# A change to a kernel

A Trainium2 kernel in Tile for eight cores. Each change is traced through the code before it is run; then its result is given, and at the end why.

## The inputs

From the reference program:

~~~python
kernel_name = 'mk_rec_standalone_d1_rec_r8_3a41ec'
~~~

The reference program's inputs, by name, type and shape, before any split over the cores:

~~~text
r_x: bfloat16 [512, 32, 128]
r_noise: bfloat16 [512, 32, 8]
L0_rec_ln1_w: bfloat16 [128]
L0_rec_ln1_b: bfloat16 [128]
L0_rec_ln2_w: bfloat16 [128]
L0_rec_ln2_b: bfloat16 [128]
L0_rec_Wq: bfloat16 [4, 128, 32]
L0_rec_Wk: bfloat16 [4, 128, 32]
L0_rec_Wv: bfloat16 [4, 128, 32]
L0_rec_Wo: bfloat16 [128, 128]
L0_rec_bo: bfloat16 [128]
L0_rec_Wr: bfloat16 [128, 8]
L0_rec_br: bfloat16 [8]
L0_rec_Wn: bfloat16 [128, 8]
L0_rec_bn: bfloat16 [8]
L0_rec_Wsk: bfloat16 [128, 1]
L0_rec_bsk: bfloat16 [1]
L0_rec_W1: bfloat16 [8, 128, 512]
L0_rec_b1: bfloat16 [8, 512]
L0_rec_W2: bfloat16 [8, 512, 128]
L0_rec_b2: bfloat16 [8, 128]
~~~

## The kernel

This version passes the check below.

~~~python
from concourse import mybir, bass
from concourse.kernels.custom_comms.mesh import tile_mesh_allgather_device
dt = mybir.dt
A = mybir.AluOpType
F = mybir.ActivationFunctionType
AX = mybir.AxisListType
BF, FP = dt.bfloat16, dt.float32
SH = ("core_a", "core_b", "hbm")
NW = 4
EPS = 1e-5
CAP = 192
NS = 8 * CAP
HC = NS // 2
H16, I32, U16 = dt.float16, dt.int32, dt.uint16
SCALE = 128.0 ** -0.5
def input_shard_spec():
    return {"r_x": (SH, None, None), "r_noise": (SH, None, None)}
def kernel(tc, ins, outs):
    nc = tc.nc
    L = lambda n: ins["L0_rec_" + n][:]
    with tc.tile_pool(name="const", bufs=1) as cp, \
         tc.tile_pool(name="work", bufs=2) as wp, \
         tc.tile_pool(name="psA", bufs=1, space=bass.MemoryType.PSUM) as psA, \
         tc.tile_pool(name="psB", bufs=4, space=bass.MemoryType.PSUM) as psB:
        nc.scalar.preload_act_table_set("natural_log_exp_and_others")
        x = cp.tile([128, NW, 4, 128], BF, name="x")
        xs = ins["r_x"].rearrange("b t c -> (b t) c").rearrange("(w p i) c -> p w i c", w=NW, p=128)
        for w in range(NW):
            nc.sync.dma_start(out=x[:, w], in_=xs[:, w])
        Wq = cp.tile([128, 4, 32], BF, name="Wq")
        Wk = cp.tile([128, 4, 32], BF, name="Wk")
        Wv = cp.tile([128, 4, 32], BF, name="Wv")
        for t, n in ((Wq, "Wq"), (Wk, "Wk"), (Wv, "Wv")):
            nc.scalar.dma_start(out=t[:], in_=L(n).rearrange("h c s -> c h s"))
        vec = cp.tile([128, 4], BF, name="vec")
        for j, n in enumerate(("ln1_w", "ln1_b", "ln2_w", "ln2_b")):
            nc.scalar.dma_start(out=vec[:, j:j + 1], in_=L(n).rearrange("(c o) -> c o", o=1))
        Wo = cp.tile([128, 128], BF, name="Wo")
        nc.scalar.dma_start(out=Wo[:], in_=L("Wo"))
        Wr = cp.tile([128, 17], BF, name="Wr")
        nc.scalar.dma_start(out=Wr[:, 0:8], in_=L("Wr"))
        nc.scalar.dma_start(out=Wr[:, 8:16], in_=L("Wn"))
        nc.scalar.dma_start(out=Wr[:, 16:17], in_=L("Wsk"))
        rows = cp.tile([1, 128 + 17], BF, name="rows")
        row = lambda n: L(n).rearrange("(o c) -> o c", o=1)
        nc.scalar.dma_start(out=rows[:, 0:128], in_=row("bo"))
        nc.scalar.dma_start(out=rows[:, 128:136], in_=row("br"))
        nc.scalar.dma_start(out=rows[:, 136:144], in_=row("bn"))
        nc.scalar.dma_start(out=rows[:, 144:145], in_=row("bsk"))
        noi = cp.tile([128, NW, 4, 8], BF, name="noi")
        nc.sync.dma_start(out=noi[:], in_=ins["r_noise"].rearrange("b t e -> (b t) e").rearrange("(w p i) e -> p w i e", w=NW, p=128))
        W1 = cp.tile([128, 8, 512], BF, name="W1")
        W2 = cp.tile([128, 8, 4, 128], BF, name="W2")
        nc.sync.dma_start(out=W1[:], in_=L("W1").rearrange("e c f -> c e f"))
        nc.sync.dma_start(out=W2[:], in_=L("W2").rearrange("e (k p) c -> p e k c", p=128))
        b1 = cp.tile([128, 8, 4], BF, name="b1")
        b2r = cp.tile([1, 8 * 128], BF, name="b2r")
        nc.sync.dma_start(out=b1[:], in_=L("b1").rearrange("e (k p) -> p e k", p=128), allow_slow_non_contiguous=True)
        nc.sync.dma_start(out=b2r[:], in_=L("b2").rearrange("(o e) c -> o (e c)", o=1))
        b2 = cp.tile([128, 8], BF, name="b2")
        nc.sync.dma_start(out=b2[:], in_=L("b2").rearrange("e c -> c e"), allow_slow_non_contiguous=True)
        b2f = cp.tile([128, 8], FP, name="b2f")
        nc.vector.tensor_copy(b2f[:], b2[:])
        vecf = cp.tile([128, 4], FP, name="vecf")
        nc.vector.tensor_copy(vecf[:], vec[:])
        b1f = cp.tile([128, 8, 4], FP, name="b1f")
        nc.vector.tensor_copy(b1f[:], b1[:])
        epst = cp.tile([128, 1], FP, name="epst")
        nc.gpsimd.memset(epst[:], EPS)
        ones = cp.tile([128, 128], BF, name="ones")
        nc.gpsimd.memset(ones[:], 1.0)
        ident = cp.tile([128, 128], BF, name="ident")
        nc.gpsimd.affine_select(out=ident[:], in_=ones[:], pattern=[[-1, 128]], compare_op=A.is_equal, fill=0.0, base=0, channel_multiplier=1)
        zer = cp.tile([128, 128], BF, name="zer")
        nc.gpsimd.memset(zer[:], 0.0)
        mask = cp.tile([128, 4, 32], BF, name="mask")
        for b in range(4):
            nc.gpsimd.affine_select(out=mask[b * 32:(b + 1) * 32], in_=zer[b * 32:(b + 1) * 32].rearrange("p (j k) -> p j k", j=4),
                                    pattern=[[0, 4], [-1, 32]], compare_op=A.is_ge, fill=-1e30, base=0, channel_multiplier=1)
        on16 = cp.tile([128, 128], H16, name="on16")
        nc.gpsimd.memset(on16[:], 1.0)
        id16 = ident
        tri = cp.tile([128, 128], BF, name="tri")
        nc.gpsimd.affine_select(out=tri[:], in_=ones[:], pattern=[[1, 128]], compare_op=A.is_gt, fill=0.0, base=0, channel_multiplier=-1)
        ioq = cp.tile([128, NS // 16], H16, name="ioq")
        nc.gpsimd.iota(ioq[:], [[1, NS // 16]], base=1, channel_multiplier=0, allow_small_or_imprecise_dtypes=True)
        ior = cp.tile([128, 16], H16, name="ior")
        nc.gpsimd.iota(ior[:], [[1, 16]], base=0, channel_multiplier=0, allow_small_or_imprecise_dtypes=True)
        tokc = cp.tile([128, 2, 4], H16, name="tokc")
        nc.gpsimd.iota(tokc[:], [[0, 2], [128, 4]], base=0, channel_multiplier=1, allow_small_or_imprecise_dtypes=True)
        ebase = cp.tile([128, 8], FP, name="ebase")
        nc.gpsimd.iota(ebase[:], [[CAP, 8]], base=16, channel_multiplier=0, allow_small_or_imprecise_dtypes=True)
        pidx = cp.tile([128, 1], I32, name="pidx")
        nc.gpsimd.iota(pidx[:], [[0, 1]], base=0, channel_multiplier=1)
        pr_i = cp.tile([128, 2], I32, name="pr_i")
        nc.vector.tensor_scalar(out=pr_i[:, 0:1], in0=pidx[:], scalar1=15, scalar2=None, op0=A.bitwise_and)
        nc.vector.tensor_scalar(out=pr_i[:, 1:2], in0=pidx[:], scalar1=4, scalar2=None, op0=A.logical_shift_right)
        pr_f = cp.tile([128, 2], FP, name="pr_f")
        nc.vector.tensor_copy(pr_f[:], pr_i[:])
        rep16 = cp.tile([128, 8, 16], H16, name="rep16")
        nc.vector.tensor_scalar(out=rep16[:], in0=ior[:].unsqueeze(1).broadcast_to([128, 8, 16]), scalar1=pr_f[:, 0:1], scalar2=None, op0=A.is_equal)
        bmask = cp.tile([128, 8], H16, name="bmask")
        nc.vector.tensor_scalar(out=bmask[:], in0=ior[:, 0:8], scalar1=pr_f[:, 1:2], scalar2=None, op0=A.is_equal)
        Mall = cp.tile([128, NW, 5, 8], BF, name="Mall")
        nc.gpsimd.memset(Mall[:], 0.0)
        Rall = cp.tile([128, NW, 5, 8], FP, name="Rall")
        x1all = cp.tile([128, NW, 4, 128], FP, name="x1all")
        nxall = cp.tile([128, NW, 512], BF, name="nxall")
        gall = cp.tile([128, NW, 2, 4], FP, name="gall")
        gov = cp.tile([128, NW, 2, 4], FP, name="gov")
        eall = cp.tile([128, NW, 2, 4, 8], FP, name="eall")
        mine = cp.tile([128, NW * 512], BF, name="mine")
        def layernorm(src, dst):
            st = wp.tile([128, 4, 6], FP, name="st")
            mv = wp.tile([128, 4, 2], FP, name="mv")
            for i in range(4):
                nc.vector.bn_stats(out=st[:, i], in_=src[:, i])
            for i in range(4):
                nc.vector.bn_aggr(out=mv[:, i], in_=st[:, i])
            rs = wp.tile([128, 4], FP, name="rs")
            nc.scalar.activation(rs[:], mv[:, :, 1], F.Ln, bias=epst[:])
            nc.scalar.activation(rs[:], rs[:], F.Exp, scale=-0.5)
            for i in range(4):
                nc.vector.tensor_scalar(out=dst[:, i], in0=src[:, i], scalar1=mv[:, i, 0:1], scalar2=rs[:, i:i + 1], op0=A.subtract, op1=A.mult)
        def transp(src, out, wcol, bcol, perm):
            p = psB.tile([128, 1024], BF, name="mmp")
            for i in range(4):
                nc.tensor.transpose(out=p[:, i * 128:(i + 1) * 128], in_=src[:, i], identity=ident[:])
            o = out.rearrange("c (q i) -> c i q", i=4) if perm else out.rearrange("c (i q) -> c i q", i=4)
            nc.scalar.activation(o, p[:, 0:512].rearrange("c (i q) -> c i q", i=4), F.Identity, bias=vecf[:, bcol:bcol + 1], scale=vecf[:, wcol:wcol + 1])
        def pre(w):
            ln = wp.tile([128, 4, 128], BF, name="ln")
            layernorm(x[:, w], ln)
            hT = wp.tile([128, 512], BF, name="hT")
            transp(ln, hT[:], 0, 1, True)
            qk = []
            for t, n in ((Wq, "qT"), (Wk, "kT")):
                p = psB.tile([128, 512], FP, name="mmp")
                nc.tensor.matmul(p[:], lhsT=t[:].rearrange("c h s -> c (h s)"), rhs=hT[:], start=True, stop=True)
                s = wp.tile([128, 512], BF, name=n)
                nc.scalar.activation(s[:], p[:], F.Copy)
                qk.append(s)
            qT, kT = qk
            pv = psB.tile([128, 512], FP, name="mmp")[:].rearrange("p (i c) -> p i c", i=4)
            for j in range(4):
                nc.tensor.matmul(pv[:, j], lhsT=hT[:, j * 128:(j + 1) * 128], rhs=Wv[:].rearrange("c h s -> c (h s)"), start=True, stop=True)
            v = wp.tile([128, 4, 128], BF, name="v")
            nc.scalar.activation(v[:], pv, F.Copy)
            sc = psA.tile([128, 4, 512], FP, name="att")
            for h in range(4):
                nc.tensor.matmul(sc[:, h, 0:128], lhsT=ident[:], rhs=mask[:].rearrange("p j k -> p (j k)"), start=True, stop=False, skip_group_check=True)
            for j in range(4):
                for b in range(4):
                    for h in range(4):
                        c = j * 128 + b * 32
                        nc.tensor.matmul(sc[b * 32:(b + 1) * 32, h, j * 32:(j + 1) * 32], lhsT=qT[h * 32:(h + 1) * 32, c:c + 32],
                                         rhs=kT[h * 32:(h + 1) * 32, c:c + 32], start=False, stop=True, skip_group_check=True, tile_position=(h * 32, b * 32))
            scv = sc[:, :, 0:128].rearrange("p h (j k) -> p h j k", j=4)
            mx = wp.tile([128, 4, 4], FP, name="mx")
            nc.vector.tensor_reduce(out=mx[:], in_=scv, axis=AX.X, op=A.max)
            dlt = wp.tile([128, 4, 4, 32], FP, name="dlt")
            nc.vector.tensor_tensor(out=dlt[:], in0=scv, in1=mx[:].unsqueeze(3).broadcast_to([128, 4, 4, 32]), op=A.subtract)
            pe = wp.tile([128, 4, 4, 32], BF, name="pe")
            nc.scalar.activation(pe[:], dlt[:], F.Exp, scale=SCALE)
            sm = wp.tile([128, 4, 4], FP, name="sm")
            nc.vector.tensor_reduce(out=sm[:], in_=pe[:], axis=AX.X, op=A.add)
            rc = wp.tile([128, 4, 4], BF, name="rc")
            with nc.allow_low_precision("softmax normaliser"):
                nc.vector.reciprocal(rc[:], sm[:])
            pn = wp.tile([128, 4, 4, 32], BF, name="pn")
            nc.gpsimd.tensor_tensor(out=pn[:], in0=pe[:], in1=rc[:].unsqueeze(3).broadcast_to([128, 4, 4, 32]), op=A.mult)
            pT = wp.tile([128, 4, 4, 32], BF, name="pT")
            nc.vector.transpose(out=pT[:].rearrange("p h j q -> p (h j q)"), in_=pn[:].rearrange("p h j q -> p (h j q)"))
            av = psA.tile([128, 4, 512], FP, name="att")
            for j in range(4):
                for h in range(4):
                    for b in range(4):
                        nc.tensor.matmul(av[h * 32:(h + 1) * 32, b, j * 32:(j + 1) * 32], lhsT=v[b * 32:(b + 1) * 32, j, h * 32:(h + 1) * 32],
                                         rhs=pT[b * 32:(b + 1) * 32, h, j], start=True, stop=True, skip_group_check=True, tile_position=(b * 32, h * 32))
            aT = wp.tile([128, 512], BF, name="aT")
            nc.scalar.activation(aT[:].rearrange("c (j b q) -> c b j q", j=4, b=4), av[:, :, 0:128].rearrange("c b (j q) -> c b j q", j=4), F.Copy)
            px = psB.tile([128, 512], FP, name="mmp")[:].rearrange("p (i c) -> p i c", i=4)
            nc.tensor.matmul(px, lhsT=ident[:], rhs=x[:, w], start=True, stop=False, skip_group_check=True)
            for i in range(4):
                nc.tensor.matmul(px[:, i], lhsT=ones[0:1, :], rhs=rows[:, 0:128], start=False, stop=False, skip_group_check=True)
                nc.tensor.matmul(px[:, i], lhsT=aT[:].rearrange("c (q i) -> c i q", i=4)[:, i], rhs=Wo[:], start=False, stop=True, skip_group_check=True)
            x1 = x1all[:, w]
            nc.scalar.activation(x1, px, F.Copy)
            ln2 = wp.tile([128, 4, 128], BF, name="ln")
            layernorm(x1, ln2)
            nxT = nxall[:, w]
            transp(ln2, nxT, 2, 3, False)
            pr = psB.tile([128, 512], FP, name="mmp")[:].rearrange("p (i c) -> p i c", i=4)
            for i in range(4):
                nc.tensor.matmul(pr[:, i, 0:17], lhsT=ones[0:1, :], rhs=rows[:, 128:145], start=True, stop=False, skip_group_check=True)
                nc.tensor.matmul(pr[:, i, 0:17], lhsT=nxT[:, i * 128:(i + 1) * 128], rhs=Wr[:], start=False, stop=True, skip_group_check=True)
            rt = wp.tile([128, 4, 17], FP, name="rt")
            nc.vector.tensor_copy(rt[:], pr[:, :, 0:17])
            t1 = wp.tile([128, 4, 8], FP, name="t1")
            nc.scalar.activation(t1[:], rt[:, :, 8:16], F.Abs)
            nc.scalar.activation(t1[:], t1[:], F.Exp, scale=-1.0)
            nc.scalar.activation(t1[:], t1[:], F.Ln, bias=1.0)
            ny = wp.tile([128, 4, 8], FP, name="ny")
            nc.vector.scalar_tensor_tensor(out=ny[:], in0=rt[:, :, 8:16], scalar=0.0, in1=t1[:], op0=A.max, op1=A.add)
            nc.vector.tensor_tensor(out=ny[:], in0=ny[:], in1=noi[:, w], op=A.mult)
            nc.vector.tensor_tensor(out=ny[:], in0=ny[:], in1=rt[:, :, 0:8], op=A.add)
            m1 = wp.tile([128, 4], FP, name="m1")
            m2 = wp.tile([128, 4], FP, name="m2")
            bc = lambda t: t[:].unsqueeze(2).broadcast_to([128, 4, 8])
            nc.vector.tensor_reduce(out=m1[:], in_=ny[:], axis=AX.X, op=A.max)
            E = eall[:, w]
            nc.vector.tensor_tensor(out=E[:, 0], in0=ny[:], in1=bc(m1), op=A.is_ge)
            nk = wp.tile([128, 4, 8], FP, name="nk")
            nc.vector.scalar_tensor_tensor(out=nk[:], in0=E[:, 0], scalar=-1e30, in1=ny[:], op0=A.mult, op1=A.add)
            nc.vector.tensor_reduce(out=m2[:], in_=nk[:], axis=AX.X, op=A.max)
            nc.vector.tensor_tensor(out=E[:, 1], in0=nk[:], in1=bc(m2), op=A.is_ge)
            ns = wp.tile([128, 4], FP, name="ns")
            nc.vector.tensor_scalar(out=ns[:], in0=rt[:, :, 16], scalar1=0.0, scalar2=None, op0=A.is_le)
            g = wp.tile([128, 2, 4], FP, name="g")
            d = wp.tile([128, 4], FP, name="d")
            nc.vector.tensor_tensor(out=d[:], in0=m2[:], in1=m1[:], op=A.subtract)
            nc.scalar.activation(d[:], d[:], F.Exp)
            s1 = wp.tile([128, 4], FP, name="s1")
            nc.vector.tensor_scalar(out=s1[:], in0=d[:], scalar1=1.0, scalar2=None, op0=A.add)
            nc.vector.reciprocal(s1[:], s1[:])
            nc.vector.tensor_tensor(out=g[:, 0], in0=ns[:], in1=s1[:], op=A.mult)
            nc.vector.tensor_tensor(out=g[:, 1], in0=g[:, 0], in1=d[:], op=A.mult)
            En = wp.tile([128, 2, 4, 8], FP, name="En")
            nc.vector.tensor_tensor(out=En[:], in0=E, in1=ns[:].unsqueeze(1).unsqueeze(3).broadcast_to([128, 2, 4, 8]), op=A.mult)
            nc.vector.tensor_tensor(out=Mall[:, w, 0:4], in0=En[:, 0], in1=En[:, 1], op=A.add)
            pk = psB.tile([128, 512], FP, name="mmp")
            pkv = pk[:, 0:40].rearrange("p (i e) -> p i e", i=5)
            nc.tensor.matmul(pkv, lhsT=tri[:], rhs=Mall[:, w], start=True, stop=False, skip_group_check=True)
            for i in range(4):
                nc.tensor.matmul(pkv[:, i + 1:5], lhsT=ones[:], rhs=Mall[:, w, i:i + 1].broadcast_to([128, 4 - i, 8]), start=False, stop=(i == 3), skip_group_check=True)
            R = Rall[:, w]
            nc.vector.tensor_copy(R, pkv)
            T = wp.tile([128, 4, 8], FP, name="T")
            nc.vector.tensor_tensor(out=T[:], in0=R[:, 0:4], in1=ebase[:].unsqueeze(1).broadcast_to([128, 4, 8]), op=A.add)
            nc.vector.scalar_tensor_tensor(out=T[:], in0=R[:, 0:4], scalar=float(CAP), in1=T[:], op0=A.is_lt, op1=A.mult)
            nc.vector.tensor_tensor(out=En[:], in0=En[:], in1=T[:].unsqueeze(1).broadcast_to([128, 2, 4, 8]), op=A.mult)
            sl = wp.tile([128, 2, 4], FP, name="sl")
            nc.vector.tensor_reduce(out=sl[:], in_=En[:], axis=AX.X, op=A.add)
            nc.vector.scalar_tensor_tensor(out=gall[:, w], in0=sl[:], scalar=0.0, in1=g[:], op0=A.is_gt, op1=A.mult)
            nc.vector.tensor_tensor(out=gov[:, w], in0=g[:], in1=gall[:, w], op=A.subtract)
            si = wp.tile([128, 2, 4], I32, name="si")
            nc.vector.tensor_copy(si[:], sl[:])
            qi = wp.tile([128, 2, 4], I32, name="qi")
            nc.vector.tensor_scalar(out=qi[:], in0=si[:], scalar1=4, scalar2=None, op0=A.logical_shift_right)
            nc.vector.tensor_scalar(out=si[:], in0=si[:], scalar1=15, scalar2=None, op0=A.bitwise_and)
            qf = wp.tile([128, 2, 4], H16, name="qf")
            rf = wp.tile([128, 2, 4], H16, name="rf")
            nc.vector.tensor_copy(qf[:], qi[:])
            nc.vector.tensor_copy(rf[:], si[:])
            Oq = wp.tile([128, 2, 4, NS // 16], H16, name="Oq")
            shp = [128, 2, 4, NS // 16]
            nc.vector.tensor_tensor(out=Oq[:], in0=ioq[:].unsqueeze(1).unsqueeze(1).broadcast_to(shp), in1=qf[:].unsqueeze(3).broadcast_to(shp), op=A.is_equal)
            Or = wp.tile([128, 2, 4, 16], H16, name="Or")
            shp = [128, 2, 4, 16]
            nc.vector.tensor_tensor(out=Or[:], in0=ior[:].unsqueeze(1).unsqueeze(1).broadcast_to(shp), in1=rf[:].unsqueeze(3).broadcast_to(shp), op=A.is_equal)
            Ow = wp.tile([128, 8, 8, 16], H16, name="Ow")
            shp = [128, 8, 8, 16]
            nc.vector.tensor_tensor(out=Ow[:], in0=Or[:].rearrange("p k i r -> p (k i) r").unsqueeze(2).broadcast_to(shp),
                                    in1=tokc[:].rearrange("p k i -> p (k i)").unsqueeze(2).unsqueeze(3).broadcast_to(shp), op=A.mult)
            slg = wp.tile([128, 2, 4], H16, name="slg")
            nc.vector.tensor_scalar(out=slg[:], in0=sl[:], scalar1=-16.0, scalar2=0.0, op0=A.add, op1=A.max)
            sb = wp.tile([128, 2, 4, 8], H16, name="sb")
            nc.vector.tensor_tensor(out=sb[:], in0=slg[:].unsqueeze(3).broadcast_to([128, 2, 4, 8]), in1=bmask[:].unsqueeze(1).unsqueeze(1).broadcast_to([128, 2, 4, 8]), op=A.mult)
            pi = psB.tile([128, 512], FP, name="mmp")
            rpl = rep16[:].rearrange("p a b -> p (a b)")
            nc.tensor.matmul(pi[:, 96:160], lhsT=rpl, rhs=sb[:].rearrange("p k i g -> p (k i g)"), start=True, stop=True, skip_group_check=True)
            for k in range(2):
                for i in range(4):
                    nc.tensor.matmul(pi[:, 0:NS // 16], lhsT=Ow[:, k * 4 + i].rearrange("p a b -> p (a b)"), rhs=Oq[:, k, i], start=(k + i == 0), stop=(k + i == 4), skip_group_check=True)
            ix = wp.tile([128, 176], U16, name="ix", bufs=4)
            nc.vector.memset(ix[:, 160:176], 0)
            nc.vector.tensor_copy(ix[:, 0:160], pi[:, 0:160])
            return ix
        def ffn(w, ix):
            xg = wp.tile([128, 2, HC], BF, name="xg")
            for k in range(2):
                nc.gpsimd.indirect_copy(xg[:, k].unsqueeze(2), nxall[:, w].unsqueeze(2), ix[:, k * HC // 16:(k + 1) * HC // 16], i_know_this_is_slow=True)
            y = wp.tile([128, NS], BF, name="y", bufs=4)
            for e in range(8):
                hh = wp.tile([128, 4, CAP], BF, name="hh")
                for k in range(4):
                    if k % 2 == 0:
                        p = psB.tile([128, 512], FP, name="mmp")
                    ps = p[:, k % 2 * 256:k % 2 * 256 + CAP]
                    nc.tensor.matmul(ps, lhsT=W1[:, e, k * 128:(k + 1) * 128], rhs=xg[:, e // 4, e % 4 * CAP:(e % 4 + 1) * CAP], start=True, stop=True, skip_group_check=True)
                    if k % 2:
                        nc.vector.tensor_scalar(out=hh[:, k], in0=ps, scalar1=b1f[:, e, k:k + 1], scalar2=0.0, op0=A.add, op1=A.max)
                    else:
                        nc.scalar.activation(hh[:, k], ps, F.Relu, bias=b1f[:, e, k:k + 1])
                py = psB.tile([128, 512], FP, name="mmp")
                for k in range(4):
                    nc.tensor.matmul(py[:, 0:CAP], lhsT=W2[:, e, k], rhs=hh[:, k], start=(k == 0), stop=(k == 3), skip_group_check=True)
                nc.scalar.activation(y[:, e * CAP:(e + 1) * CAP], py[:, 0:CAP], F.Identity, bias=b2f[:, e:e + 1])
            return y
        def combine(w, ix, y):
            yg = wp.tile([128, 2, 516], BF, name="yg")
            ov = mine[:].rearrange("p (w i c) -> p w i c", w=NW, i=4)
            for k in range(2):
                nc.gpsimd.indirect_copy(yg[:, k].unsqueeze(2), y[:].unsqueeze(2), ix[:, 96 + k * 32:96 + k * 32 + 33], i_know_this_is_slow=True)
                p = psB.tile([128, 1024], BF, name="mmp")
                for i in range(4):
                    nc.tensor.transpose(out=p[:, i * 128:(i + 1) * 128], in_=yg[:, k, i * 128:(i + 1) * 128], identity=ident[:])
                for i in range(4):
                    nc.vector.scalar_tensor_tensor(out=(x1all[:, w, i] if k == 0 else ov[:, w, i]), in0=p[:, i * 128:(i + 1) * 128], scalar=gall[:, w, k, i:i + 1], in1=x1all[:, w, i], op0=A.mult, op1=A.add)
        def dense(w):
            G = wp.tile([128, 4, 8], FP, name="G")
            t2 = wp.tile([128, 4, 8], FP, name="t2")
            nc.vector.tensor_tensor(out=G[:], in0=eall[:, w, 0], in1=gov[:, w, 0].unsqueeze(2).broadcast_to([128, 4, 8]), op=A.mult)
            nc.vector.tensor_tensor(out=t2[:], in0=eall[:, w, 1], in1=gov[:, w, 1].unsqueeze(2).broadcast_to([128, 4, 8]), op=A.mult)
            nc.vector.tensor_tensor(out=G[:], in0=G[:], in1=t2[:], op=A.add)
            for e in range(8):
                hh = wp.tile([128, 4, 512], BF, name="hh")
                for k in range(4):
                    p = psB.tile([128, 512], FP, name="mmp")
                    nc.tensor.matmul(p[:], lhsT=W1[:, e, k * 128:(k + 1) * 128], rhs=nxall[:, w], start=True, stop=True)
                    if k % 2:
                        nc.vector.tensor_scalar(out=hh[:, k], in0=p[:], scalar1=b1f[:, e, k:k + 1], scalar2=0.0, op0=A.add, op1=A.max)
                    else:
                        nc.scalar.activation(hh[:, k], p[:], F.Relu, bias=b1f[:, e, k:k + 1])
                py = psB.tile([128, 512], FP, name="mmp")[:].rearrange("p (i c) -> p i c", i=4)
                for i in range(4):
                    nc.tensor.matmul(py[:, i], lhsT=ones[0:1, :], rhs=b2r[:, e * 128:(e + 1) * 128], start=True, stop=False, skip_group_check=True)
                    for k in range(4):
                        nc.tensor.matmul(py[:, i], lhsT=hh[:, k, i * 128:(i + 1) * 128], rhs=W2[:, e, k], start=False, stop=(k == 3), skip_group_check=True)
                for i in range(4):
                    nc.vector.scalar_tensor_tensor(out=x1all[:, w, i], in0=py[:, i], scalar=G[:, i, e:e + 1], in1=x1all[:, w, i], op0=A.mult, op1=A.add)
        ix = {}
        y = {}
        ix[0] = pre(0)
        ix[1] = pre(1)
        y[0] = ffn(0, ix[0])
        ix[2] = pre(2)
        y[1] = ffn(1, ix[1])
        ix[3] = pre(3)
        flg = cp.tile([128, 1], FP, name="flg")
        flgi = cp.tile([128, 1], I32, name="flgi")
        nc.vector.tensor_reduce(out=flg[:], in_=Rall[:, :, 4], axis=AX.XY, op=A.max)
        nc.vector.tensor_copy(flgi[:], flg[:])
        rv = nc.values_load(flgi[0:1, 0:1])
        with tc.If(rv > CAP):
            for w in range(NW):
                dense(w)
        combine(0, ix[0], y[0])
        y[2] = ffn(2, ix[2])
        combine(1, ix[1], y[1])
        y[3] = ffn(3, ix[3])
        combine(2, ix[2], y[2])
        combine(3, ix[3], y[3])
        ev = cp.tile([128, 8, NW * 512], BF, name="ev")
        tile_mesh_allgather_device(tc, ev[:], mine[:], "R p f -> S p R f", replica_groups=[list(range(8))])
        of = outs[0].rearrange("b t c -> (b t) c").rearrange("(r w p i) c -> p r w (i c)", r=8, w=NW, p=128)
        for r in range(8):
            nc.sync.dma_start(out=of[:, r], in_=ev[:, r].rearrange("p (w f) -> p w f", w=NW))
~~~

## The check

Each version is built for the chip and then run in the instruction-level simulator with its race detector on. The run must end, and the outputs must be finite and agree with the reference within bounds. A version can fail by a data race, a semaphore race, a deadlock, NaN or inf, wrong values, a read of memory that it has not written, or a refusal by the build. The simulator fills memory that was never written with NaN and refuses most reads of bytes that still belong to an earlier tile. Tile gives a tile its slot at its first write; tiles of one tag take their slots in the order in which the code first writes them, while other ready work may be reordered; a deadlock over slots is found when the kernel is built.

## Change 1, to the kernel above

~~~diff
--- before.py
+++ after.py
@@ -8,7 +8,7 @@
 SH = ("core_a", "core_b", "hbm")
 NW = 4
 EPS = 1e-5
-CAP = 192
+CAP = 96
 NS = 8 * CAP
 HC = NS // 2
 H16, I32, U16 = dt.float16, dt.int32, dt.uint16
~~~

### Trace

1. The diff has one hunk: `CAP = 192` becomes `CAP = 96`.
   - Derived constants: `NS = 8 * CAP` goes 1536 → 768, `HC = NS // 2` goes 768 → 384, and `NS // 16` goes 96 → 48.
   - Tiles and values touched: `ioq`, `ebase`, `Oq`, `xg`, `hh`, `y`, the `is_lt` threshold, the `rv > CAP` branch, the `ix` slices in `ffn`, and the columns used of PSUM tile `pi` and of the tiles behind `ps` and `py` in `ffn` (tag `mmp`, 4 slots).

2. Slot numbering. `ebase` is an iota with step 96 and base 16, so slot = 16 + 96·e + rank, with rank 0..95. The first slot is 16 and the last is 16 + 672 + 95 = 783. Shifted right by 4, that gives 1..48. `ioq` holds 1..48 in 48 columns, so every kept slot has exactly one match in `Oq`. Dropped entries have `sl` = 0 and quotient 0, which matches nothing, as intended.

3. Gather in `ffn`. `ix[:, k * HC // 16:(k + 1) * HC // 16]` is 0:24 for k = 0 and 24:48 for k = 1, with 24·16 = 384 = HC indices each. For e = 0, `xg[:, 0, 0:96]`; for e = 4, `xg[:, 1, 0:96]`; for e = 7, `xg[:, 1, 288:384]`. All lie inside the tile. `ps` takes columns 0:96 or 256:352 of one bank. `y` is written at 0:96, then on to 672:768, which is all 768 columns.

4. Gather in `combine`. `ix[:, 96 + k * 32:96 + k * 32 + 33]` is 96:129 and 128:161, with literal offsets. Those values come from `slg`, which is at most 783 − 16 = 767, inside `y` of 768 columns. Column 160 is zeroed by `nc.vector.memset(ix[:, 160:176], 0)`. The range holds.

5. Literal 96 in the layout of `pi`: do the writes still cover what is read? The first writer is `nc.tensor.matmul(pi[:, 96:160], lhsT=rpl, ...)`, with 8·8 = 64 columns, 96..159. The next eight matmuls write `pi[:, 0:NS // 16]`, now 0..47, with `rhs=Oq[:, k, i]` of 48 columns. Before the change they wrote 0..95 and met the first range exactly. Now no instruction writes columns 48..95 of this tile, which is 48·4 = 192 bytes per partition at byte offsets 192..383.

6. The reader is `nc.vector.tensor_copy(ix[:, 0:160], pi[:, 0:160])`, whose range is literal and includes columns 48..95. What sits there? The `mmp` tiles of `pre(0)`, in first-write order, are: `transp` p (slot 0), q (1), k (2), `pv` (3), `px` (0), second `transp` p (1), `pr` (2), `pk` (3), `pi` (0). So `pi` takes the slot of `px`, which was written over all 512 fp32 columns. Columns 48..95 still carry `px` data.

7. Does `start=True` on the first `pi` matmul make those bytes belong to `pi`? The Trainium skill's PSUM page says such a matmul clears the has_written bits of its zero region and leaves the data alone. Bytes of the bank that it does not write keep their old contents. The columns therefore remain the earlier tile's data when VectorE reads them.

8. Do the stale values matter numerically? Columns 48..95 of `ix` are not used: `ffn` reads 0:48 and `combine` reads 96:161. The numbers would be harmless, yet the read itself is of bytes still owned by `px`, which the check refuses. It happens in the first `pre(0)`, on every core and every schedule, because no writer exists for those columns.

9. Overflow path. 512 tokens with two experts each give at most 1024 assignments over eight experts, about 128 per expert if none is skipped, so rank ≥ 96 may occur. Then `T` is 0, `gall` is 0 and `gov` keeps the gate; `rv > CAP` admits `dense`, which adds those terms through `G`. The flag is the maximum total count, so a count of 97 or more triggers it, exactly when rank 96 exists. This branch closes as consistent.

10. Space and legality. Every CAP-dependent tile shrinks, operand dtypes are unchanged, and all matmul outputs stay within one bank. Nothing new is refused here.

11. Weighing: routing, the gather in `ffn` and overflow follow the new constant, while `pi[:, 0:160]` keeps the old one. The forecast is a refused read of another tile's bytes at the copy into `ix` in `pre(0)`, certain on every schedule and ahead of any output comparison.

Verdict before the run: it reads memory that it has not written, or goes out of bounds (chance of passing: 7 in 100).

### Result

The version read memory that it had not written, or went out of bounds.

~~~text
concourse.bass_interp.WorkerFailure: Worker process crashed during simulation: 1 (exit code 1), 2 (exit code 1), 3 (exit code 1), 4 (exit code 1), 5 (exit code 1), 6 (exit code 1), 7 (exit code 1), 8 (exit code 1)
Worker 1 raised RuntimeError: Attempt to read data for psum tensor mmp_505 (id: 11) accessed memory that's potentially conflicting with
- mmp_395 (line 182, id: 7)
(The other workers' errors are in this exception's `raised`, and on stderr.)
~~~

## Trying a fix

Step 6 found it: `mmp_505` is `pi`, and `mmp_395` of line 182 is `px`, whose slot `pi` reuses. The reader must cover only what the matmuls write, columns 0 to `NS // 16` and 96 to 160; columns 48 to 95 of `ix` have no consumer.

~~~diff
--- before.py
+++ after.py
@@ -275,5 +275,6 @@
             ix = wp.tile([128, 176], U16, name="ix", bufs=4)
             nc.vector.memset(ix[:, 160:176], 0)
-            nc.vector.tensor_copy(ix[:, 0:160], pi[:, 0:160])
+            nc.vector.tensor_copy(ix[:, 0:NS // 16], pi[:, 0:NS // 16])
+            nc.vector.tensor_copy(ix[:, 96:160], pi[:, 96:160])
             return ix
         def ffn(w, ix):
~~~

Both copies now read only columns that `pi`'s own matmuls wrote. `ffn` takes `ix` columns 0 to 47 and `combine` takes 96 to 160, so the unwritten columns of `ix` stay unread. No tile grows and no slot is added. The remaining risk is `dense`, which may run more often with a threshold of 96; its gates and PSUM writes look complete, so a pass is expected. Chance of passing: 90 in 100.

The patched version passed the check.

The pass confirms that narrowing the read removes the refused access; the patched version was not run on a chip. By the code the patch only quiets the check: the columns it no longer copies had no consumer, so every value that is used is the same with and without it. The smaller CAP is kept, at the price of a second copy. The idle columns 48..95 stay in `pi` and `ix`, and the literal 96 stays in `pi[:, 96:160]` and in `combine`, so a CAP above 192 would make the two written ranges overlap. The result does not show whether `dense` ran.

## Why change 1 failed

The deciding rule is the checker's, given in the check and the message: most reads of bytes still belonging to an earlier tile are refused, the `tensor_copy` here among them, whether or not their values are used later. What protected the copy before the change was that `NS // 16` equalled the literal 96, so the two written ranges joined.

On a chip only the checker's complaint would be missing: by the code, `ffn` reads `ix` columns 0..47 and `combine` 96..160, so the stale columns are unused. This is not run.

The trace in hindsight. Steps 5 and 6 decided it. Step 10 is false in "Every CAP-dependent tile shrinks": `ebase` takes its values from CAP yet stays [128, 8], and `pi` stays [128, 512]. The first result settles that the stale bytes are refused although unused; it stopped before the `dense` branch. The patched version passed with `dense` unchanged, so that branch needed no repair for this check, but no message shows whether it was entered, and the gates of step 9 remain reasoned from the code.

To carry over. When a constant that sizes one written range of a tile shrinks, compare the union of all writes with every range that is read; columns that no instruction writes keep what the slot held before.
